# Retuned slot tables for attention row-max, query, key and LN3 work, with the third LN3/Wx chunk handled after the slot loop

A Trainium2 kernel in raw Bass, reviewed for correctness before it was run.

## The reference

~~~python
import numpy as np
import jax
import jax.numpy as jnp
def _softmax(x, axis=-1):
    return jax.nn.softmax(x, axis=axis)
def _gelu(x):
    return jax.nn.gelu(x, approximate=True)
def _silu(x):
    return jax.nn.silu(x)
def _sigmoid(x):
    return jax.nn.sigmoid(x)
def _layernorm(x, axis=-1, eps=1e-05):
    m = jnp.mean(x, axis=axis, keepdims=True)
    v = jnp.var(x, axis=axis, keepdims=True)
    return (x - m) / jnp.sqrt(v + eps)
def _scatter_add(tgt, idx, src, axis=0):
    return tgt.at[idx].add(src)
def _segment_sum(src, seg, n):
    return jax.ops.segment_sum(src, seg, n)
kernel_name = 'mk_conv_attn_hybrid_d2_conv_nchw128_r2_171883'
def setup_inputs(seed: int=0):
    np.random.seed(seed)
    _w = jnp.asarray
    def _rec_inputs():
        import jax
        import jax.numpy as jnp
        _gk = jax.random.key(seed)
        x = -0.0005207 + 1.001 * jax.random.normal(jax.random.fold_in(_gk, 1), (4, 64, 32, 32), jnp.float32)
        return x
    x = _rec_inputs()
    def _L0_conv_setup():
        import jax, jax.numpy as jnp
        import numpy as np
        B, C, H, W = (4, 64, 32, 32)
        MEDIA_C = 32
        key = jax.random.key(seed)
        ks = jax.random.split(key, 5)
        return {'x': jax.random.normal(ks[0], (B, C, H, W), dtype=jnp.float32), 'wq': jax.random.normal(ks[1], (MEDIA_C, C), dtype=jnp.float32) * (1.0 / np.sqrt(C)), 'wk': jax.random.normal(ks[2], (MEDIA_C, C), dtype=jnp.float32) * (1.0 / np.sqrt(C)), 'wv': jax.random.normal(ks[3], (MEDIA_C, C), dtype=jnp.float32) * (1.0 / np.sqrt(C)), 'wo': jax.random.normal(ks[4], (C, MEDIA_C), dtype=jnp.float32) * (1.0 / np.sqrt(MEDIA_C))}
    _L0_conv_all = _L0_conv_setup()
    _L0_conv_in = {k: v for k, v in _L0_conv_all.items() if k in ('wq', 'wk', 'wv', 'wo')}
    del _L0_conv_all
    def _L1_attn_setup():
        import jax, jax.numpy as jnp
        import numpy as np
        NEG_INF = -1e+30
        key = jax.random.key(seed)
        ks = jax.random.split(key, 5)
        B, N, D, H = (4, 1024, 64, 8)
        scale = 0.02
        return {'x': jax.random.normal(ks[0], (B, N, D), dtype=jnp.float32), 'Wq': jax.random.normal(ks[1], (D, D * H), dtype=jnp.float32) * scale, 'Wk': jax.random.normal(ks[2], (D, D * H), dtype=jnp.float32) * scale, 'Wv': jax.random.normal(ks[3], (D, D * H), dtype=jnp.float32) * scale, 'Wo': jax.random.normal(ks[4], (D * H, D), dtype=jnp.float32) * scale}
    _L1_attn_all = _L1_attn_setup()
    _L1_attn_in = {k: v for k, v in _L1_attn_all.items() if k in ('Wq', 'Wk', 'Wv', 'Wo')}
    del _L1_attn_all
    def _L1_ffn_setup():
        import jax, jax.numpy as jnp
        import numpy as np
        BN_EPS = 1e-05
        key = jax.random.key(seed)
        k1, k2, k3 = jax.random.split(key, 3)
        B, T, I, H = (32, 1024, 64, 64)
        x = jax.random.normal(k1, (B, T, I), dtype=jnp.float32)
        W = jax.random.normal(k2, (H, I), dtype=jnp.float32) * (1.0 / np.sqrt(I))
        V = jnp.linalg.qr(jax.random.normal(k3, (H, H), dtype=jnp.float32))[0]
        gamma = jnp.ones((H,), dtype=jnp.float32)
        beta = jnp.zeros((H,), dtype=jnp.float32)
        return {'x': x, 'W': W, 'V': V, 'gamma': gamma, 'beta': beta}
    _L1_ffn_all = _L1_ffn_setup()
    _L1_ffn_in = {k: v for k, v in _L1_ffn_all.items() if k in ('W', 'V', 'gamma', 'beta')}
    del _L1_ffn_all
    return {'x': x, 'L0_conv_wq': _L0_conv_in['wq'], 'L0_conv_wk': _L0_conv_in['wk'], 'L0_conv_wv': _L0_conv_in['wv'], 'L0_conv_wo': _L0_conv_in['wo'], 'L1_attn_Wq': _L1_attn_in['Wq'], 'L1_attn_Wk': _L1_attn_in['Wk'], 'L1_attn_Wv': _L1_attn_in['Wv'], 'L1_attn_Wo': _L1_attn_in['Wo'], 'L1_ffn_W': _L1_ffn_in['W'], 'L1_ffn_V': _L1_ffn_in['V'], 'L1_ffn_gamma': _L1_ffn_in['gamma'], 'L1_ffn_beta': _L1_ffn_in['beta']}
def reference(x, L0_conv_wq, L0_conv_wk, L0_conv_wv, L0_conv_wo, L1_attn_Wq, L1_attn_Wk, L1_attn_Wv, L1_attn_Wo, L1_ffn_W, L1_ffn_V, L1_ffn_gamma, L1_ffn_beta):
    import jax
    import jax.numpy as jnp
    def _L0_conv_ref(x, wq, wk, wv, wo):
        import jax, jax.numpy as jnp
        import numpy as np
        B, C, H, W = (4, 64, 32, 32)
        MEDIA_C = 32
        b, c, h, w = x.shape
        n = h * w
        xf = x.reshape(b, c, n)
        q = jnp.einsum('mc,bcn->bmn', wq, xf)
        k = jnp.einsum('mc,bcn->bmn', wk, xf)
        v = jnp.einsum('mc,bcn->bmn', wv, xf)
        att = jnp.einsum('bmi,bmj->bij', k, q)
        att = jax.nn.softmax(att, axis=2)
        agg = jnp.einsum('bij,bmj->bmi', att, v)
        out = x + jnp.einsum('cm,bmn->bcn', wo, agg).reshape(b, c, h, w)
        return out
    def _L1_attn_ref(x, Wq, Wk, Wv, Wo):
        import jax, jax.numpy as jnp
        import numpy as np
        NEG_INF = -1e+30
        B, N, D = x.shape
        H = Wq.shape[1] // D
        q = (x @ Wq).reshape(B, N, H, D).transpose(0, 2, 1, 3)
        k = (x @ Wk).reshape(B, N, H, D).transpose(0, 2, 1, 3)
        v = (x @ Wv).reshape(B, N, H, D).transpose(0, 2, 1, 3)
        scores = jnp.einsum('bhqd,bhkd->bhqk', q, k) / D ** 0.5
        causal = jnp.triu(jnp.ones((N, N), dtype=bool), k=1)
        scores = jnp.where(causal[None, None], NEG_INF, scores)
        attn = jax.nn.softmax(scores, axis=-1)
        out = jnp.einsum('bhqk,bhkd->bhqd', attn, v)
        out = out.transpose(0, 2, 1, 3).reshape(B, N, H * D)
        return out @ Wo
    def _L1_ffn_ref(x, W, V, gamma, beta):
        import jax, jax.numpy as jnp
        import numpy as np
        BN_EPS = 1e-05
        B, T, H = (x.shape[0], x.shape[1], W.shape[0])
        Wx = jnp.einsum('bti,hi->bth', x, W)
        flat = Wx.reshape(B * T, H)
        mean = jnp.mean(flat, axis=0)
        var = jnp.var(flat, axis=0)
        Wx = ((flat - mean) * jax.lax.rsqrt(var + BN_EPS) * gamma + beta).reshape(B, T, H)
        Vt = V.T
        def step(yt, wx_t):
            yt = jax.nn.sigmoid(wx_t + yt @ Vt)
            return (yt, yt)
        y0 = jnp.zeros((B, H), dtype=Wx.dtype)
        _, ys = jax.lax.scan(step, y0, jnp.swapaxes(Wx, 0, 1))
        return jnp.swapaxes(ys, 0, 1)
    def _gn(v, G=32, eps=1e-05):
        B_, C_, H_, W_ = v.shape
        g = v.reshape(B_, G, C_ // G, H_, W_)
        m = jnp.mean(g, axis=(2, 3, 4), keepdims=True)
        s = jnp.var(g, axis=(2, 3, 4), keepdims=True)
        return ((g - m) / jnp.sqrt(s + eps)).reshape(v.shape)
    def _ln_c(v, eps=1e-06):
        m = jnp.mean(v, axis=1, keepdims=True)
        s = jnp.var(v, axis=1, keepdims=True)
        return (v - m) / jnp.sqrt(s + eps)
    def _ln_t(v, eps=1e-05):
        m = jnp.mean(v, axis=-1, keepdims=True)
        s = jnp.var(v, axis=-1, keepdims=True)
        return (v - m) / jnp.sqrt(s + eps)
    def _to_tokens(v):
        B_, C_, H_, W_ = v.shape
        return v.reshape(B_, C_, H_ * W_).transpose(0, 2, 1)
    def _from_tokens(t, like):
        B_, C_, H_, W_ = like.shape
        return t.transpose(0, 2, 1).reshape(B_, C_, H_, W_)
    x = _L0_conv_ref(x, L0_conv_wq, L0_conv_wk, L0_conv_wv, L0_conv_wo)
    t = _to_tokens(x)
    t = t + _L1_attn_ref(_ln_t(t), L1_attn_Wq, L1_attn_Wk, L1_attn_Wv, L1_attn_Wo)
    t = t + _L1_ffn_ref(_ln_t(t), L1_ffn_W, L1_ffn_V, L1_ffn_gamma, L1_ffn_beta)
    x = _from_tokens(t, x)
    return x
_drawn_inputs = setup_inputs
def setup_inputs(seed=0):
    import zlib
    import numpy as np
    out = dict(_drawn_inputs(seed))
    spreads = {'L1_ffn_gamma': (1.0, 0.6), 'L1_ffn_beta': (0.0, 0.569)}
    factors = {'L1_attn_Wq': 8.0, 'L1_attn_Wk': 8.0, 'L1_attn_Wv': 8.0, 'L1_attn_Wo': 8.0}
    for name, (base, spread) in spreads.items():
        noise = np.random.default_rng([zlib.crc32(name.encode()), seed]).standard_normal(out[name].shape)
        drawn = base * np.exp(spread * noise) if base else spread * noise
        out[name] = jnp.asarray(drawn.astype(out[name].dtype))
    for name, factor in factors.items():
        out[name] = (out[name] * factor).astype(out[name].dtype)
    return out
~~~

## The kernel before

This version passed the check below.

Parts that the change does not touch are left out, as marked.

~~~python
import concourse.bass as bass
from concourse import mybir
from contextlib import ExitStack
B, C, N = 4, 64, 1024
MC = 32
H, D = 8, 64
P = 128
NT = N // P
CW = 512
NC = N // CW
TPC = CW // P
HEADS = B * H
PO = C + 1
CONV_ITEMS, ATTN_ITEMS = NT * NC, 9
PAIRS = H // 2
UNITS = B + B * PAIRS
ITEMS = B * CONV_ITEMS + B * H * ATTN_ITEMS
HALVES = B * NC + B * H * NC
ST_RING, MX_RING, P_RING, E_RING, Q_RING, S_RING = 3, 2, 10, 10, 3, 4
LAG = 6
CONV_WHOLE, ATTN_WHOLE = 4, 6
LN_EPS = 1e-5
HALF_SWEEPS = 5
FULL_SWEEPS = 5
RESIDUAL_LIMIT = 2.0 ** -19
K_IDENT, K_AVG, K_MASK_T, K_MASK_R = 0, 128, 256, 384
CONST_COLS = 512
NEG = -1e30
ATTN_RUNS = [
# ... lines 30 to 33 left out
    [(1, 4, 4, 0)],
    [(2, 4, 4, 0)],
    [(3, 4, 4, 0)],
    [(4, 4, 4, 0)],
    [(5, 5, 3, 0), (7, 7, 1, 3)],
]
SPLIT_ITEM = 2
ATTN_ITEM_OF_HALF = (2, 8)
ATTN_MAXES = [
    ([(3, 0, 4, 0)], 4, 20, 1),
    ([(0, 0, 1, 0), (2, 0, 3, 1)], 1, 3, 1),
    ([(1, 0, 2, 0), (5, 4, 2, 2)], 2, 16, 8),
    ([(4, 0, 4, 0)], 4, 8, 1),
    ([(4, 4, 1, 0), (6, 4, 3, 1)], 1, 11, 1),
    ([(5, 0, 4, 0)], 4, 25, 1),
    ([(6, 0, 4, 0)], 4, 15, 1),
    ([(7, 0, 4, 0)], 4, 28, 1),
    ([(7, 4, 4, 0)], 4, 29, 1),
]
ATTN_MAX_COLS = 32
CONV_PREP = list(range(-12, 4))
ATTN_PREP = [-22 + 2 * (k // 2) for k in range(2 * ATTN_ITEMS)]
ATTN_PREP_1 = [-21 + 2 * (k // 2) for k in range(2 * ATTN_ITEMS)]
PROJECTIONS = ((False, 0), (True, 0), (True, 1), (False, 1))
PROJECT_SLOTS = (-19, -17, -15, -10)
CONV_MAXT_SLOTS, CONV_VALUES_SLOT, CONV_VALUES_SLOT_0 = (-4, 4), -2, 2
QUERY_SLOTS, QUERY_SLOTS_1 = (-30, -26), (-25, -23)
ATTN_MAXT_SLOT, ATTN_VALUES_SLOTS = -4, (-2, 2)
FIRST_SLOT = -12
LN1_GROUPS = ((0, 1), (1, 2), (2, B))
LN1_SLOT, LN1_PACE = (22, 66, 96), (0, 1, 2)
LN1_STEP_SLOTS = ((24, 25, 26), (75, 77, 79), (129, 131, 133))
LN1_APPLY_SLOT = (27, 81, 148, 220)
KEY_SLOTS = ((32, 34), (90, 94), (154, 158), (226, 230))
MATRIX_SLOTS = (8, 10, 24, 26)
LN3_SLOT = (143, 215, 287)
LN3_PAIR_SLOT = 233
LN3_THIRD_SLOT = 305
LN3_TRANSPOSE_SLOTS, WX_SLOTS = (248, 256, 350), (252, 262, 352)
LAST_STATS_SLOT = 346
def first_slot(v):
    return CONV_ITEMS * v if v < B else CONV_ITEMS * B + 2 * ATTN_ITEMS * (v - B)
def unit_of(i):
    return i // CONV_ITEMS if i < CONV_ITEMS * B else B + (i - CONV_ITEMS * B) // (2 * ATTN_ITEMS)
def batch_of(v):
    return v if v < B else (v - B) // PAIRS
def runs_of(i):
    n = i - first_slot(unit_of(i))
    return [(n % NT, n // NT * TPC, TPC, 0)] if unit_of(i) < B else ATTN_RUNS[n // 2]
def value_runs(i):
    v = unit_of(i)
    n = (i - first_slot(v)) // 2
    if v < B or n not in (SPLIT_ITEM, SPLIT_ITEM + 1):
        return [(i, run) for run in runs_of(i)]
    if n == SPLIT_ITEM:
        return [(i, runs_of(i)[0])]
    return [(i - 2, runs_of(i - 2)[1])] + [(i, run) for run in runs_of(i)]
def last_turn(i):
    v = unit_of(i)
    return i + 2 if v >= B and (i - first_slot(v)) // 2 == SPLIT_ITEM else i
# ... lines 94 to 101 left out
CLOSED_BY = [(v, c, 0, first_slot(v) + NT * (c + 1) - 1) for v in range(B) for c in range(NC)] \
# ... lines 103 to 106 left out
def prep_slots(v):
    slots = CONV_PREP if v < B else ATTN_PREP_1 if v == B else ATTN_PREP
    return [first_slot(v) + s for s in slots]
PREPS = sorted((g, v, k) for v in range(UNITS) for k, g in enumerate(prep_slots(v)))
AUXES = sorted(
# ... lines 112 to 117 left out
    + [(first_slot(v) + s, 1, "queries", 2 * v + c) for v in range(B, UNITS)
       for c, s in enumerate(QUERY_SLOTS_1 if v == B else QUERY_SLOTS)]
    + [(first_slot(v) + s, 1, "values", 2 * v + c) for v in range(B, UNITS)
       for c, s in enumerate(ATTN_VALUES_SLOTS)]
    + [(g, 2, "matrix", k) for k, g in enumerate(MATRIX_SLOTS)]
    + [(g, 3, "keys", 2 * b + c) for b in range(B) for c, g in enumerate(KEY_SLOTS[b])]
    + [(g, 4, "ln3_transpose", k) for k, g in enumerate(LN3_TRANSPOSE_SLOTS)]
    + [(g, 4, "wx", k) for k, g in enumerate(WX_SLOTS)]
)
def preps_at(g):
# ... lines 128 to 144 left out
def build(nc, x_cm, x_tm, conv_w, conv_vo, attn_w, ffn, gb, const, out):
    f32, f16, bf16, i32 = mybir.dt.float32, mybir.dt.float16, mybir.dt.bfloat16, mybir.dt.int32
    ALU, ACT, AX = mybir.AluOpType, mybir.ActivationFunctionType, mybir.AxisListType.X
    SCALE = float(D) ** -0.5
    ctx = ExitStack()
    with ctx:
        def sb(name, shape, dt=f32):
            return ctx.enter_context(nc.sbuf_tensor(name, shape, dt))
        def sem(name):
            return ctx.enter_context(nc.semaphore(name))
# ... lines 155 to 207 left out
        xh = sb("ln_out", [P, NT, 2, C])
        xh3 = sb("ln3_tokens", [P, NT * B * C])
        xh3T = sb("ln3_channels", [P, 2 * N])
        t2T = sb("tokens_channels", [P, 2 * CW])
        wx = xc[:, 2 * N:4 * N]
        wx_raw = xc[:, 0:2 * N]
        wx16 = sb("wx_fp16", [P, 2 * N], f16)
        v16 = sb("v_fp16", [P, P], f16)
# ... lines 216 to 219 left out
        zsw = x16[:].bitcast(f32).rearrange("p (k c) -> p k c", k=4)
        bst = sb("bn_stats", [P, 8, 6])
        bmv = sb("bn_mean_var", [P, 2])
        bwk = sb("bn_scratch", [P, 8])
# ... lines 224 to 228 left out
        diff = x16[:].bitcast(f32)
        outt = xh3T
        banks = [ctx.enter_context(nc.psum_tensor(f"bank{i}", [P, CW], f32)) for i in range(8)]
        ST, MX, OT, AUX = banks[0:3], banks[3:5], banks[5:7], banks[7]
        LN_BANKS, WX_BANKS, BN_BANK = (MX[0], OT[1]), (ST[2], AUX), OT[0]
        V_BANKS = [MX[0], MX[1], OT[1], OT[0]]
        T2_BANKS = [ST[0], ST[1], OT[1], MX[1]]
        FLAG_BANK, SEQ_BANK = MX[0], MX[1]
        HW = CW // 2
# ... lines 238 to 264 left out
        s_rstd1 = sem("ln_rstd_ready")
        s_values = sem("values_accumulated")
        s_recip = sem("reciprocal")
        s_scaled = sem("outputs_scaled")
        s_added = sem("outputs_added")
        s_chain = sem("dve_chain")
        s_pool_chain = sem("pool_chain")
        s_xt = sem("ln_out_ready")
        s_xs = sem("attn_keys_split_dma")
        s_rstd3 = sem("ln3_rstd_ready")
        s_l3 = sem("ln3_ready")
        s_l3t = sem("ln3_third_batch_ready")
        s_tr = sem("ln3_transposes_in_psum")
        s_trc = sem("ln3_transposes_copied")
        s_t2 = sem("token_transposes_in_psum")
        s_t2c = sem("token_transposes_copied")
        s_wxp = sem("wx_in_psum")
        s_bn1 = sem("bn_means_local")
        s_bn2 = sem("bn_averages_in_psum")
        s_bn3 = sem("bn_averages_read")
        s_bn5 = sem("bn_affine_ready")
        s_wx = sem("wx_ready")
        s_wx16 = sem("wx16_ready")
        s_v = sem("sweep_products")
        s_z = sem("sweep_pre_activations")
        s_y = sem("sweep_chunks")
        s_df = sem("last_step_chunks")
        s_dm = sem("last_step_max_ready")
        s_dmt = sem("last_step_max_transposed")
        s_flag = sem("flag_ready")
        s_sv = sem("sequential_products")
        s_sz = sem("sequential_pre_activations")
        s_sy = sem("sequential_steps")
        s_out = sem("out_added")
        s_store = sem("out_stored")
        block = ctx.enter_context(nc.Block())
        CHAIN = [0]
        OPENED = set()
        LAST_SLOT = ITEMS + LAG
        FIRST_BANKS = ST[0], ST[1], ST[2], OT[1]
        def chunk(y, k):
            return y[:, k // 2, 1 + (k % 2) * CW:1 + (k % 2 + 1) * CW]
        def of_heads(t, r):
# ... lines 308 to 316 left out
        def wx_parts(k):
            if k < 3:
                return [(slice(k * CW, (k + 1) * CW), wx_raw[:, k * CW:(k + 1) * CW])]
            return [(slice(k * CW + h * HW, k * CW + (h + 1) * HW), WX_BANKS[h][:, 0:HW]) for h in range(2)]
        def pe_split_product(o, stationary, moving):
            nc.tensor.matmul(o, stationary[0], moving[0], start=True, stop=False)
            return nc.tensor.matmul(o, stationary[1], moving[1], start=False, stop=True)
        def pe_conv_prep(m):
            _, v, k = PREPS[m]
            if m >= MX_RING:
                nc.tensor.wait_ge(s_prep_used, m - MX_RING + 1)
            o, q = MX[m % MX_RING], q_hi[v % Q_RING]
            t, part = k // NC, k % NC
            if (t, part) in ((0, 0), (0, 1), (TPC, 0)):
# ... lines 331 to 335 left out
            nc.tensor.matmul(o[:], q[:, t * P:(t + 1) * P], cxs[:, v * N + part * CW:v * N + (part + 1) * CW],
                             start=True, stop=True).then_inc(s_prep, 1)
        def pe_max_masks(m):
            _, v, k = PREPS[m]
            nc.tensor.wait_ge(s_prep_used, m + 2 - MX_RING)
            for r in range(2):
                opened = False
                for t, j0, tiles, at in ATTN_MAXES[k // 2][0]:
                    if j0 + tiles - 1 == t:
                        end = (at + tiles) * P
                        nc.tensor.matmul(MX[(m + r) % MX_RING][:, end - P:end], identbf[:], masks[:, 1, :],
                                         start=not opened, stop=False, skip_group_check=True)
                        opened = True
        def pe_maxes(m):
            _, v, k = PREPS[m]
# ... lines 351 to 356 left out
            for t, j0, tiles, at in runs:
                for r in range(2):
                    last[r] = nc.tensor.matmul(MX[(m + r) % MX_RING][:, at * P:(at + tiles) * P],
                                               q[rows(r), t * P:(t + 1) * P],
                                               xs_hi[rows(r), b * N + j0 * P:b * N + (j0 + tiles) * P],
                                               start=not masked, stop=True, skip_group_check=True)
            for r in range(2):
                last[r].then_inc(s_prep, 1)
        def pe_conv_scores(i):
# ... lines 366 to 371 left out
            nc.tensor.matmul(ST[i % ST_RING][:], cxs[:, v * N + j * P:v * N + (j + 1) * P],
                             q_hi[v % Q_RING][:, t0 * P:(t0 + tiles) * P],
                             start=True, stop=True).then_inc(s_scores, 1)
        def pe_score_masks(i):
            nc.tensor.wait_ge(s_probs, i + 2 - ST_RING)
# ... lines 377 to 401 left out
        def pe_values(i):
# ... lines 403 to 411 left out
            for item, (j, t0, tiles, at) in value_runs(i):
                for k in range(tiles):
# ... lines 414 to 426 left out
                    nc.tensor.matmul(dst, hi, v_hi[v % 2][:, j, r, :], start=opens, stop=False,
                                     skip_group_check=True)
                    nc.tensor.matmul(dst[:, 0:C], hi, v_lo[v % 2][:, j, r, :], start=False, stop=False,
                                     skip_group_check=True)
                    ins = nc.tensor.matmul(dst, lo, v_hi[v % 2][:, j, r, :], start=False, stop=True,
                                           skip_group_check=True)
            ins.then_inc(s_values, 1)
        def pe_transpose(dst, source, k, t):
            g = ((k % 2) * TPC + t) * B * C + (k // 2) * P
            return nc.tensor.transpose(dst[:, t * P:(t + 1) * P], source[:, g:g + P], cst[:, K_IDENT:K_IDENT + P])
        def pe_transposes(dst, source, k):
            for t in range(TPC):
                ins = pe_transpose(dst, source, k, t)
# ... lines 440 to 445 left out
        def pe_aux(m):
# ... lines 447 to 449 left out
            if what == "conv_matrix":
                nc.tensor.wait_ge(s_cvo, 16)
                ins = nc.tensor.matmul(AUX[:, 0:C], cvo[:, 0:P], cvo[:, P:P + C], start=True, stop=True)
            elif what == "max_transpose_half":
                nc.tensor.wait_ge(s_rowmax, k + 1)
# ... lines 455 to 483 left out
            elif what == "matrix":
                if k == 0:
                    nc.tensor.wait_ge(s_w, 16)
                    nc.tensor.wait_ge(s_wt, 3)
                r = C * (k % 2)
                for pair in range(H // 2):
                    if k < 2:
                        ins = nc.tensor.matmul(AUX[:, pair * C:(pair + 1) * C], wqT[r:r + C, pair, :],
                                               wkT[r:r + C, pair, 0:C], start=True, stop=True)
                    else:
                        ins = nc.tensor.matmul(AUX[:, pair * C:(pair + 1) * C], wvT[r:r + C, pair, :],
                                               wo[r:r + C, pair, :], start=True, stop=True)
            elif what == "keys":
                if k % 2 == 0:
                    nc.tensor.wait_ge(s_xt, k // 2 + 1)
                for t in range(TPC):
                    ins = nc.tensor.transpose(AUX[:, t * P:(t + 1) * P],
                                              xh[:, k % 2 * TPC + t, :, :].rearrange("p a c -> p (a c)"),
                                              cst[:, K_IDENT:K_IDENT + P])
            elif what == "ln3_transpose":
                nc.tensor.wait_ge(s_l3, k + 1)
                if k == 2:
                    nc.tensor.wait_ge(s_l3t, 1)
                ins = pe_transposes(AUX, xh3, k)
            elif what == "wx":
                if k == 0:
                    nc.tensor.wait_ge(s_ffn, 32)
                ins = nc.tensor.matmul(AUX[:], ffn_w[:, 0, :], xh3T[:, k * CW:(k + 1) * CW], start=True, stop=True)
            ins.then_inc(s_aux, 1)
        @block.tensor
        def _(pe):
            pe.wait_ge(s_cws, 1)
            for k in range(4):
                if k % 2 == 0:
                    pe.wait_ge(s_x16, k // 2 + 1)
                pe_project(FIRST_BANKS[k], k).then_inc(s_first, 1)
            pe_aux(0)
            for g in range(FIRST_SLOT, LAST_SLOT):
                if g == CONV_MAXT_SLOTS[0]:
                    pe.wait_ge(s_cst, 16)
                if g == LAG:
                    pe.wait_ge(s_init, 2)
                for i in TURNS_AT.get(g, ()):
                    pe_values(i)
                for m in auxes_at(g):
                    pe_aux(m)
                preps, items = preps_at(g), items_at(g)
                pairs = [ms[0] for ms in preps if len(ms) == 2]
                singles = [ms[0] for ms in preps if len(ms) == 1]
                for m in singles[:1]:
                    pe_conv_prep(m)
                if len(items) == 1:
                    pe_conv_scores(g)
                for m in singles[1:]:
                    pe_conv_prep(m)
                for m in pairs:
                    pe_max_masks(m)
                if len(items) == 2:
                    pe_score_masks(g)
                for m in pairs:
                    pe_maxes(m)
                if len(items) == 2:
                    pe_scores(g)
            pe.wait_ge(s_l3t, 2)
            for t in range(TPC):
                pe.wait_ge(s_l3, 4 + t)
                ins = pe_transpose(LN_BANKS[t // 2], xh3, 3, t)
                if t % 2:
                    ins.then_inc(s_tr, 1)
            pe.wait_ge(s_aux_used, len(AUXES))
            for h in range(2):
                pe.wait_ge(s_trc, h + 1)
                nc.tensor.matmul(WX_BANKS[h][:, 0:HW], ffn_w[:, 0, :], xh3T[:, 3 * CW + h * HW:3 * CW + (h + 1) * HW],
                                 start=True, stop=True).then_inc(s_wxp, 1)
            for k in (3, 2):
                pe_transposes(T2_BANKS[k], tok, k).then_inc(s_t2, 1)
            pe.wait_ge(s_bn1, 1)
            nc.tensor.matmul(BN_BANK[:, 0:2], cst[:, K_AVG:K_AVG + P], bmv[:], start=True, stop=True) \
                .then_inc(s_bn2, 1)
            for k in range(2):
                pe_transposes(T2_BANKS[k], tok, k).then_inc(s_t2, 1)
            pe.wait_ge(s_bn3, 1)
            pe.wait_ge(s_t2c, 2)
            for w in range(HALF_SWEEPS):
                for k in range(4):
                    if w == 0:
                        pe.wait_ge(s_wx16, k + 1)
                    pe.wait_ge(s_y, 4 * w + k + 1)
                    yp = y16[w % 2][:, k // 2, (k % 2) * CW:(k % 2) * CW + CW]
                    nc.tensor.matmul(V_BANKS[k][:], ident16[:], wx16[:, k * CW:(k + 1) * CW], start=True, stop=False)
                    nc.tensor.matmul(V_BANKS[k][:], v16[:], yp, start=False, stop=True).then_inc(s_v, 1)
            for w in range(FULL_SWEEPS):
                for k in range(4):
                    pe.wait_ge(s_y, 4 * (HALF_SWEEPS + w) + k + 1)
                    yp = y32[w % 2][:, k // 2, (k % 2) * CW:(k % 2) * CW + CW]
                    nc.tensor.matmul(V_BANKS[k][:], ffn_w[:, 1, :], yp, start=True, stop=True).then_inc(s_v, 1)
            pe.wait_ge(s_dm, 1)
            nc.tensor.transpose(FLAG_BANK[0:1, 0:P], dmax[:, 4:5], cst[:, K_IDENT:K_IDENT + P]).then_inc(s_dmt, 1)
            pe.wait_ge(s_flag, 1)
            f = pe.value_load(flag[0:1, 0:1], min_val=0, max_val=1)
            yl = y32[FULL_SWEEPS % 2]
            with pe.If(f > 0):
                with pe.Fori(0, N) as t:
                    pe.wait_ge(s_sy, t + 1)
                    nc.tensor.matmul(SEQ_BANK[:, 0:2], ffn_w[:, 1, :],
                                     yl[:, :, bass.ds(t, 1)].rearrange("p a b -> p (a b)"),
                                     start=True, stop=True).then_inc(s_sv, 1)
        def act_item(i):
            nc.scalar.wait_ge(s_scores, i + 1)
            if i >= E_RING and whole(i - E_RING):
                nc.scalar.wait_ge(s_values, last_turn(i - E_RING) + 1)
            elif i >= E_RING:
                nc.scalar.wait_ge(s_rest, rests(i - E_RING))
            o, scale = ST[i % ST_RING], 1.0 if unit_of(i) < B else SCALE
            ins = nc.scalar.activation(e32[:, i % E_RING, :], o[:], ACT.Exp, scale=scale)
            if not whole(i):
# ... lines 600 to 603 left out
        def act_project(o, k):
            v, (is_key, c) = k // 4, PROJECTIONS[k % 4]
            if is_key:
                return nc.scalar.activation(cxs[:, v * N + c * CW:v * N + (c + 1) * CW], o[:], ACT.Identity,
                                            bias=one[:])
            return nc.scalar.activation(q_hi[v % Q_RING][:, c * CW:(c + 1) * CW], o[:], ACT.Copy)
        def act_aux(m):
            _, _, what, k = AUXES[m]
# ... lines 612 to 614 left out
            if what == "conv_matrix":
                nc.scalar.activation(wov_hi[:], AUX[:, 0:C], ACT.Copy).then_inc(s_aux_cast, 1)
            elif what == "project":
                act_project(AUX, k).then_inc(s_aux_cast, 1)
            elif what == "conv_values":
                if k >= 2:
                    nc.scalar.wait_ge(s_values, first_slot(k - 1))
                x = AUX[:].rearrange("p (t c) -> p t c", c=C)
                nc.scalar.activation(v32[k % 2][:, :, 0, 0:C], x, ACT.Copy)
                nc.scalar.activation(v_hi[k % 2][:, :, 0, 0:C], x, ACT.Copy).then_inc(s_aux_cast, 1)
            elif what == "values":
                v, c = k // 2, k % 2
                nc.scalar.wait_ge(s_values, first_slot(v - 1))
                x, tiles = AUX[:].rearrange("p (t r c) -> p t r c", r=2, c=C), slice(c * TPC, (c + 1) * TPC)
                nc.scalar.activation(v32[v % 2][:, tiles, :, 0:C], x, ACT.Copy)
                nc.scalar.activation(v_hi[v % 2][:, tiles, :, 0:C], x, ACT.Copy).then_inc(s_aux_cast, 1)
            elif what == "queries":
                nc.scalar.activation(q_hi[k // 2 % Q_RING][:, k % 2 * CW:(k % 2 + 1) * CW], AUX[:],
                                     ACT.Copy).then_inc(s_aux_cast, 1)
            elif what == "matrix":
                nc.scalar.activation(of_heads(a_hi if k < 2 else pr_hi, k % 2), aux_by_pair(),
                                     ACT.Copy).then_inc(s_aux_cast, 1)
            elif what == "keys":
                nc.scalar.activation(xs_hi[:, k * CW:(k + 1) * CW], AUX[:], ACT.Copy).then_inc(s_aux_cast, 1)
            elif what == "ln3_transpose":
                nc.scalar.activation(xh3T[:, k * CW:(k + 1) * CW], AUX[:], ACT.Copy).then_inc(s_aux_used, 1)
            else:
                nc.scalar.activation(wx_raw[:, k * CW:(k + 1) * CW], AUX[:], ACT.Copy).then_inc(s_aux_used, 1)
        @block.scalar
        def _(act):
            act.dma_start(xc[C:P, 0:CW], x_cm[0][:, 0:CW]).then_inc(s_x[0], 16)
            act.dma_start(xc[C:P, CW:N], x_cm[0][:, CW:N]).then_inc(s_x_later, 16)
            act.dma_start(cst[:], const).then_inc(s_cst, 16)
            act.dma_start(aw[:].rearrange("p w g c -> p (w g c)"), attn_w).then_inc(s_w, 16)
            act.wait_ge(s_one, 1)
            nc.scalar.activation(act_table[:], one[:], ACT.Exp)
            for k in range(4):
                act.wait_ge(s_first, k + 1)
                act_project(FIRST_BANKS[k], k).then_inc(s_first_cast, 1)
            act_aux(0)
            for g in range(FIRST_SLOT, LAST_SLOT):
                for m in auxes_at(g):
                    act_aux(m)
                for i in items_at(g):
                    act_item(i)
            nc.scalar.activation(act_table[:], cst[:, 0:1], ACT.Sigmoid)
            for h in range(2):
                act.wait_ge(s_tr, h + 1)
                nc.scalar.activation(xh3T[:, 3 * CW + h * HW:3 * CW + (h + 1) * HW], LN_BANKS[h][:, (2 * h) * P:(2 * h + 2) * P],
                                     ACT.Copy).then_inc(s_trc, 1)
            for k in (3, 2):
                act.wait_ge(s_t2, 4 - k)
                nc.scalar.activation(t2T[:, (k - 2) * CW:(k - 1) * CW], T2_BANKS[k][:], ACT.Copy).then_inc(s_t2c, 1)
            act.wait_ge(s_bn5, 1)
            for k in range(4):
                for cols, src in wx_parts(k):
                    ins = nc.scalar.activation(y16[0][:, k // 2, 1 + cols.start - k // 2 * N:1 + cols.stop - k // 2 * N],
                                               src, ACT.Sigmoid, scale=bwk[:, 5:6], bias=bwk[:, 6:7])
                ins.then_inc(s_y, 1)
            for w in range(HALF_SWEEPS):
                dst = y16[(w + 1) % 2] if w < HALF_SWEEPS - 1 else y32[0]
                for k in range(4):
                    act.wait_ge(s_v, 4 * w + k + 1)
                    if w >= 1:
                        act.wait_ge(s_v, min(4 * w + k + 1, 4 * (w - 1) + k + 2))
                    nc.scalar.activation(dst[:, k // 2, 1 + (k % 2) * CW:1 + (k % 2) * CW + CW],
                                         V_BANKS[k][:], ACT.Sigmoid).then_inc(s_y, 1)
            for w in range(FULL_SWEEPS):
                dst = y32[(w + 1) % 2]
                for k in range(4):
                    act.wait_ge(s_z, 4 * w + k + 1)
                    nc.scalar.activation(dst[:, k // 2, 1 + (k % 2) * CW:1 + (k % 2) * CW + CW],
                                         zsw[:, k, :], ACT.Sigmoid).then_inc(s_y, 1)
            act.wait_ge(s_flag, 1)
            f = act.value_load(flag[0:1, 0:1], min_val=0, max_val=1)
            yl = y32[FULL_SWEEPS % 2]
            with act.If(f > 0):
                with act.Fori(0, N) as t:
                    act.wait_ge(s_sz, t + 1)
                    nc.scalar.activation(yl[:, :, bass.ds(t + 1, 1)].rearrange("p a b -> p (a b)"), zseq[:],
                                         ACT.Sigmoid).then_inc(s_sy, 1)
        def dve_prep(m):
            _, v, k = PREPS[m]
            o = MX[m % MX_RING]
            nc.vector.wait_ge(s_prep, m + 1)
            if v < B:
# ... lines 701 to 826 left out
        def dve_norms(g):
# ... lines 828 to 848 left out
            if g == LAST_STATS_SLOT + 5:
                x, y, mean, scale = ln3_views_of_half(0, B - 1, B)
                link(nc.vector.tensor_tensor(out=y, in0=x, in1=mean, op=ALU.subtract))
                nc.vector.tensor_tensor(out=y, in0=y, in1=scale, op=ALU.mult).then_inc(s_l3, 1)
        def last_stats(c):
            for t in range(c * TPC, (c + 1) * TPC):
                ins = nc.vector.bn_stats(stats3[:, t, :], tok[:, (t * B + B - 1) * C:(t + 1) * B * C])
            link(ins)
            for t in range(c * TPC, (c + 1) * TPC):
# ... lines 858 to 860 left out
        def _(dve):
            link(nc.vector.memset(one[:], 0.0))
            nc.vector.memset(one[0:1, :], 1.0).then_inc(s_one, 1)
            dve.wait_ge(s_cw, 16)
            link(nc.vector.tensor_copy(cw_hi[:], cw[:]))
            nc.vector.tensor_tensor(out=cw_lo[:], in0=cw[:], in1=cw_hi[:], op=ALU.subtract).then_inc(s_cws, 1)
            for h, loaded in enumerate((s_x[0], s_x_later)):
                cols = slice(h * CW, (h + 1) * CW)
                dve.wait_ge(loaded, 32)
                link(nc.vector.tensor_copy(x16[:, cols], xc[:, cols]))
                nc.vector.tensor_tensor(out=x16[C:P, cols], in0=xc[C:P, cols], in1=x16[C:P, cols],
# ... lines 872 to 880 left out
            for g in range(FIRST_SLOT, LAST_SLOT):
# ... lines 882 to 896 left out
                            dve_rowmax_half(v, c)
                for v in range(B, UNITS):
                    if g == prep_slots(v)[-1]:
                        dve_rowmax(v)
                for m in auxes_at(g):
                    dve_aux(m)
                dve_norms(g)
            dve.wait_ge(s_added, HALVES - 1)
            dve.wait_ge(s_scaled, HALVES)
            dst = tok3[:, TPC:NT, (B - 1) * C:B * C]
            link(nc.vector.tensor_tensor(out=dst, in0=scaled[:, (HALVES - 1) % S_RING, :, :], in1=dst, op=ALU.add))
            last_stats(1)
            for step in range(4):
                ln3_rstd(step, B - 1, B, TPC, NT)
            for t in range(TPC, NT):
                n = t * B + B - 1
                nc.vector.tensor_scalar(xh3[:, n * C:(n + 1) * C], tok[:, n * C:(n + 1) * C], mv[:, n, 0:1],
                                        rstd[:, n:n + 1], ALU.subtract, ALU.mult).then_inc(s_l3, 1)
            for i in range(2):
                nc.vector.memset(y32[i][:, :, 0:1], 0.0)
            nc.vector.tensor_copy(v16[:], ffn_w[:, 1, :])
            dve.wait_ge(s_wxp, 1)
            nc.vector.bn_stats(bst[:, 6, :], WX_BANKS[0][:, 0:HW])
            dve.wait_ge(s_wxp, 2)
            link(nc.vector.bn_stats(bst[:, 7, :], WX_BANKS[1][:, 0:HW]))
            nc.vector.bn_aggr(bmv[:], bst[:].rearrange("p k c -> p (k c)")).then_inc(s_bn1, 1)
            dve.wait_ge(s_bn1, 1)
            dve.wait_ge(s_bn2, 1)
            avg = BN_BANK
            nc.vector.tensor_copy(bwk[:, 0:1], avg[:, 0:1])
            nc.vector.tensor_tensor(out=bwk[:, 1:2], in0=bmv[:, 0:1], in1=avg[:, 0:1], op=ALU.subtract)
            nc.vector.tensor_scalar_add(bwk[:, 2:3], avg[:, 1:2], 1e-5).then_inc(s_bn3, 1)
            dve.wait_ge(s_bn3, 1)
            link(nc.vector.scalar_tensor_tensor(out=bwk[:, 3:4], in0=bwk[:, 1:2], scalar=bwk[:, 1:2], in1=bwk[:, 2:3],
                                                op0=ALU.mult, op1=ALU.add))
            r, t = bwk[:, 4:5], bwk[:, 7:8]
            nc.vector.tensor_scalar(bwk[:, 2:3], bwk[:, 3:4], -0.5, None, ALU.mult)
            dve_rsqrt_start(r, bwk[:, 3:4])
            for _ in range(3):
                link(nc.vector.scalar_tensor_tensor(out=t, in0=r, scalar=r, in1=bwk[:, 2:3],
                                                    op0=ALU.mult, op1=ALU.mult))
                link(nc.vector.scalar_tensor_tensor(out=r, in0=t, scalar=1.5, in1=r, op0=ALU.add, op1=ALU.mult))
            link(nc.vector.tensor_tensor(out=bwk[:, 5:6], in0=bwk[:, 4:5], in1=gbt[:, 0:1], op=ALU.mult))
            link(nc.vector.tensor_tensor(out=bwk[:, 7:8], in0=bwk[:, 5:6], in1=bwk[:, 0:1], op=ALU.mult))
            nc.vector.tensor_tensor(out=bwk[:, 6:7], in0=gbt[:, 1:2], in1=bwk[:, 7:8],
                                    op=ALU.subtract).then_inc(s_bn5, 1)
            dve.wait_ge(s_bn5, 1)
            for dst, done in ((wx16, s_wx16), (wx, s_wx)):
                for k in range(4):
                    if k == 3 and dst is wx16:
                        dve.wait_ge(s_y, 4)
                    for cols, src in wx_parts(k):
                        ins = nc.vector.tensor_scalar(dst[:, cols], src, bwk[:, 5:6], bwk[:, 6:7], ALU.mult, ALU.add)
                    ins.then_inc(done, 1)
            ya, yb = y32[(FULL_SWEEPS - 1) % 2], y32[FULL_SWEEPS % 2]
            ALL = 4 * (HALF_SWEEPS + FULL_SWEEPS)
# ... lines 953 to 955 left out
            def step_max(k):
                dve.wait_ge(s_df, k + 1)
                return nc.vector.tensor_reduce(out=dmax[:, k:k + 1], in_=diff[:, k * CW:(k + 1) * CW], axis=AX,
                                               op=ALU.max, apply_absolute_value=True)
            dve.wait_ge(s_wx, 4)
            dve.wait_ge(s_t2, 4)
            dve.wait_ge(s_t2c, 2)
            for w in range(FULL_SWEEPS):
                for k in range(4):
                    dve.wait_ge(s_v, 4 * (HALF_SWEEPS + w) + k + 1)
                    if w:
                        dve.wait_ge(s_y, 4 * (HALF_SWEEPS + w) + k + 1)
                    nc.vector.tensor_tensor(out=zsw[:, k, :], in0=V_BANKS[k][:], in1=wx[:, k * CW:(k + 1) * CW],
                                            op=ALU.add).then_inc(s_z, 1)
                    if w == FULL_SWEEPS - 1 and k == 2:
                        dve.wait_ge(s_y, ALL + 1)
                        out_add(0)
            step_max(0)
            for k in range(1, 4):
                dve.wait_ge(s_y, ALL + k + 1)
                out_add(k)
                ins = step_max(k)
            link(ins)
            nc.vector.reduce_max(dmax[:, 4:5], dmax[:, 0:4], AX).then_inc(s_dm, 1)
            dve.wait_ge(s_dmt, 1)
            link(nc.vector.reduce_max(dmax[0:1, 5:6], FLAG_BANK[0:1, 0:P], AX))
            nc.vector.tensor_scalar(flag[0:1, 0:1], dmax[0:1, 5:6], RESIDUAL_LIMIT, None, ALU.is_gt).then_inc(s_flag, 1)
            dve.wait_ge(s_flag, 1)
            f = dve.value_load(flag[0:1, 0:1], min_val=0, max_val=1)
            with dve.If(f > 0):
                nc.vector.memset(diff[:, 0:1], 0.0).then_inc(s_sy, 1)
                wx2 = wx[:].rearrange("p (a n) -> p a n", a=2)
                with dve.Fori(0, N) as t:
                    dve.wait_ge(s_sv, t + 1)
                    nc.vector.tensor_tensor(out=zseq[:], in0=SEQ_BANK[:, 0:2],
                                            in1=wx2[:, :, bass.ds(t, 1)].rearrange("p a b -> p (a b)"),
                                            op=ALU.add).then_inc(s_sz, 1)
                dve.wait_ge(s_sy, N + 1)
                dve.wait_ge(s_store, 4 * 16)
                for k in range(4):
                    out_add(k)
# ... lines 997 to 1015 left out
        POOL_STEPS = [0]
# ... lines 1017 to 1083 left out
        def _(sp):
# ... lines 1085 to 1091 left out
            sp.dma_start(tok[:], x_tm).then_inc(s_tok, 16)
            sp.dma_start(ffn_w[:], ffn).then_inc(s_ffn, 16)
            sp.dma_start(gbt[:], gb).then_inc(s_ffn, 16)
            for m, (_, _, what, k) in enumerate(AUXES):
# ... lines 1096 to 1123 left out
AUX_OF = {(what, k): m for m, (_, _, what, k) in enumerate(AUXES)}
SPLIT_AUXES = ("project", "conv_matrix", "conv_values", "values", "queries", "matrix", "keys")
AUX_CASTS_BY = [sum(what in SPLIT_AUXES for _, _, what, _ in AUXES[:m + 1])
                for m in range(len(AUXES))]
TURNS_AT, HALVES_AT = {}, {}
# ... lines 1129 to 1136 left out
def kernel(x, L0_conv_wq, L0_conv_wk, L0_conv_wv, L0_conv_wo, L1_attn_Wq, L1_attn_Wk, L1_attn_Wv, L1_attn_Wo,
# ... lines 1138 to 1146 left out
    for i, w in enumerate((L0_conv_wq, L0_conv_wk)):
        for part in range(1, 4):
            conv_w[:, i, part * MC:(part + 1) * MC] = np.tile(np.asarray(w).T, (2, 1))
# ... lines 1150 to 1156 left out
    gb = np.stack([np.tile(np.asarray(L1_ffn_gamma), 2), np.tile(np.asarray(L1_ffn_beta), 2)], axis=1)
# ... lines 1158 to 1167 left out
    aps = {k: nc.dram_tensor(f"in_{k}", v.shape, mybir.dt.from_np(v.dtype), kind="ExternalInput").ap()
           for k, v in arrays.items()}
    out = nc.dram_tensor("out", (B * C, N), mybir.dt.float32, kind="ExternalOutput").ap()
# ... lines 1171 to 1174 left out
~~~

## The change

The change issues attention row-max products and queries two slots earlier, moves LN3 statistics four slots later, and refits keys, LN3 transposes and Wx products into free AUX slots. The third LN3 chunk needs batch 3, which finishes only at the end, so its transpose and Wx product leave the loop where they held up the tensor queue. They now run in the tail through the idle banks `MX[1]` and `ST[0]`. A new semaphore `s_wxc` announces the copied chunk to the BatchNorm statistics and to the later user of `ST[0]`.

~~~diff
--- before.py
+++ after.py
@@ -51,26 +51,26 @@
     ([(7, 4, 4, 0)], 4, 29, 1),
 ]
 ATTN_MAX_COLS = 32
 CONV_PREP = list(range(-12, 4))
-ATTN_PREP = [-22 + 2 * (k // 2) for k in range(2 * ATTN_ITEMS)]
-ATTN_PREP_1 = [-21 + 2 * (k // 2) for k in range(2 * ATTN_ITEMS)]
+ATTN_PREP = [-24 + 2 * (k // 2) for k in range(2 * ATTN_ITEMS)]
+ATTN_PREP_1 = [-23 + 2 * (k // 2) for k in range(2 * ATTN_ITEMS)]
 PROJECTIONS = ((False, 0), (True, 0), (True, 1), (False, 1))
 PROJECT_SLOTS = (-19, -17, -15, -10)
 CONV_MAXT_SLOTS, CONV_VALUES_SLOT, CONV_VALUES_SLOT_0 = (-4, 4), -2, 2
-QUERY_SLOTS, QUERY_SLOTS_1 = (-30, -26), (-25, -23)
+QUERY_SLOTS, QUERY_SLOTS_1 = (-32, -28), (-27, -25)
 ATTN_MAXT_SLOT, ATTN_VALUES_SLOTS = -4, (-2, 2)
 FIRST_SLOT = -12
 LN1_GROUPS = ((0, 1), (1, 2), (2, B))
 LN1_SLOT, LN1_PACE = (22, 66, 96), (0, 1, 2)
 LN1_STEP_SLOTS = ((24, 25, 26), (75, 77, 79), (129, 131, 133))
 LN1_APPLY_SLOT = (27, 81, 148, 220)
-KEY_SLOTS = ((32, 34), (90, 94), (154, 158), (226, 230))
+KEY_SLOTS = ((32, 34), (88, 92), (154, 160), (226, 232))
 MATRIX_SLOTS = (8, 10, 24, 26)
-LN3_SLOT = (143, 215, 287)
-LN3_PAIR_SLOT = 233
-LN3_THIRD_SLOT = 305
-LN3_TRANSPOSE_SLOTS, WX_SLOTS = (248, 256, 350), (252, 262, 352)
+LN3_SLOT = (147, 219, 291)
+LN3_PAIR_SLOT = 237
+LN3_THIRD_SLOT = 309
+LN3_TRANSPOSE_SLOTS, WX_SLOTS = (250, 256), (254, 262)
 LAST_STATS_SLOT = 346
 def first_slot(v):
     return CONV_ITEMS * v if v < B else CONV_ITEMS * B + 2 * ATTN_ITEMS * (v - B)
 def unit_of(i):
@@ -282,8 +282,9 @@
         s_bn1 = sem("bn_means_local")
         s_bn2 = sem("bn_averages_in_psum")
         s_bn3 = sem("bn_averages_read")
         s_bn5 = sem("bn_affine_ready")
+        s_wxc = sem("wx_third_chunk_copied")
         s_wx = sem("wx_ready")
         s_wx16 = sem("wx16_ready")
         s_v = sem("sweep_products")
         s_z = sem("sweep_pre_activations")
@@ -501,10 +502,8 @@
                                               xh[:, k % 2 * TPC + t, :, :].rearrange("p a c -> p (a c)"),
                                               cst[:, K_IDENT:K_IDENT + P])
             elif what == "ln3_transpose":
                 nc.tensor.wait_ge(s_l3, k + 1)
-                if k == 2:
-                    nc.tensor.wait_ge(s_l3t, 1)
                 ins = pe_transposes(AUX, xh3, k)
             elif what == "wx":
                 if k == 0:
                     nc.tensor.wait_ge(s_ffn, 32)
@@ -544,23 +543,28 @@
                     pe_maxes(m)
                 if len(items) == 2:
                     pe_scores(g)
             pe.wait_ge(s_l3t, 2)
+            pe.wait_ge(s_l3, 3)
+            pe_transposes(MX[1], xh3, 2).then_inc(s_tr, 1)
+            pe.wait_ge(s_trc, 1)
+            nc.tensor.matmul(ST[0][:], ffn_w[:, 0, :], xh3T[:, 2 * CW:3 * CW], start=True, stop=True).then_inc(s_wxp, 1)
             for t in range(TPC):
                 pe.wait_ge(s_l3, 4 + t)
                 ins = pe_transpose(LN_BANKS[t // 2], xh3, 3, t)
                 if t % 2:
                     ins.then_inc(s_tr, 1)
             pe.wait_ge(s_aux_used, len(AUXES))
             for h in range(2):
-                pe.wait_ge(s_trc, h + 1)
+                pe.wait_ge(s_trc, h + 2)
                 nc.tensor.matmul(WX_BANKS[h][:, 0:HW], ffn_w[:, 0, :], xh3T[:, 3 * CW + h * HW:3 * CW + (h + 1) * HW],
                                  start=True, stop=True).then_inc(s_wxp, 1)
             for k in (3, 2):
                 pe_transposes(T2_BANKS[k], tok, k).then_inc(s_t2, 1)
             pe.wait_ge(s_bn1, 1)
             nc.tensor.matmul(BN_BANK[:, 0:2], cst[:, K_AVG:K_AVG + P], bmv[:], start=True, stop=True) \
                 .then_inc(s_bn2, 1)
+            pe.wait_ge(s_wxc, 1)
             for k in range(2):
                 pe_transposes(T2_BANKS[k], tok, k).then_inc(s_t2, 1)
             pe.wait_ge(s_bn3, 1)
             pe.wait_ge(s_t2c, 2)
@@ -657,10 +661,14 @@
                     act_aux(m)
                 for i in items_at(g):
                     act_item(i)
             nc.scalar.activation(act_table[:], cst[:, 0:1], ACT.Sigmoid)
+            act.wait_ge(s_tr, 1)
+            nc.scalar.activation(xh3T[:, 2 * CW:3 * CW], MX[1][:], ACT.Copy).then_inc(s_trc, 1)
+            act.wait_ge(s_wxp, 1)
+            nc.scalar.activation(wx_raw[:, 2 * CW:3 * CW], ST[0][:], ACT.Copy).then_inc(s_wxc, 1)
             for h in range(2):
-                act.wait_ge(s_tr, h + 1)
+                act.wait_ge(s_tr, h + 2)
                 nc.scalar.activation(xh3T[:, 3 * CW + h * HW:3 * CW + (h + 1) * HW], LN_BANKS[h][:, (2 * h) * P:(2 * h + 2) * P],
                                      ACT.Copy).then_inc(s_trc, 1)
             for k in (3, 2):
                 act.wait_ge(s_t2, 4 - k)
@@ -914,11 +922,14 @@
                                         rstd[:, n:n + 1], ALU.subtract, ALU.mult).then_inc(s_l3, 1)
             for i in range(2):
                 nc.vector.memset(y32[i][:, :, 0:1], 0.0)
             nc.vector.tensor_copy(v16[:], ffn_w[:, 1, :])
-            dve.wait_ge(s_wxp, 1)
+            dve.wait_ge(s_wxc, 1)
+            for h in (4, 5):
+                nc.vector.bn_stats(bst[:, h, :], wx_raw[:, h * HW:(h + 1) * HW])
+            dve.wait_ge(s_wxp, 2)
             nc.vector.bn_stats(bst[:, 6, :], WX_BANKS[0][:, 0:HW])
-            dve.wait_ge(s_wxp, 2)
+            dve.wait_ge(s_wxp, 3)
             link(nc.vector.bn_stats(bst[:, 7, :], WX_BANKS[1][:, 0:HW]))
             nc.vector.bn_aggr(bmv[:], bst[:].rearrange("p k c -> p (k c)")).then_inc(s_bn1, 1)
             dve.wait_ge(s_bn1, 1)
             dve.wait_ge(s_bn2, 1)
~~~

## The check

The check is the build for the chip, then a run in the instruction-level simulator with its race detector on. The run must end, and the outputs must be finite and agree with the reference within bounds. The ways it can end:

A. it passes
B. a data race: two accesses to the same memory (SBUF, PSUM or DRAM) that nothing orders, a PSUM bank conflict among them
C. a semaphore race: a wait that different increments can meet, or an increment or clear that is not ordered with a wait and can change what the wait sees
D. deadlock or hang: instructions wait on each other for ever, whether the build finds the cycle, the simulator stops, or the run times out
E. NaN or inf turns up in an output or on the way
F. wrong values: finite, but they differ from the reference by more than the check allows
G. a read of memory that was never written or still holds another tile's data, or an access out of bounds
H. the build refuses the kernel: no space, an operand or instruction that the hardware rules do not allow, or a check of the builder such as low-precision accumulation
I. the chip stops the program with an error

## The review, before the run

**Tail semaphores.**
- `s_tr` rises to 1 for chunk 2, then to 2 and 3 at t=1 and t=3. ACT waits for 1, then `h + 2` = 2, 3.
- `s_trc` rises to 1, 2, 3 on ACT. PE waits for 1, then 2, 3.
- `s_wxp` rises to 1 (`ST[0]`), then 2 and 3 (`WX_BANKS`). ACT waits for 1 and DVE for 2 and 3.
- `s_wxc` has one increment, waited on by DVE and PE.

In the code shown, each of these has a single incrementing engine and every consumer is renumbered.

**Tail order.** PE waits `s_l3t` 2 and `s_l3` 3. DVE supplies the third `s_l3` at slot 351, independent of the new work. PE transposes, ACT copies, PE multiplies, ACT copies. DVE reaches `wait_ge(s_wxc, 1)` only after issuing `s_l3` 4 to 7, which PE needs next. There is no cycle.

**`MX[1]`.** The last pair preps are at 334-24+16 = 326. DVE reads them before the last `s_rowmax` and before `s_l3` reaches 3. `T2_BANKS[3]` rewrites the bank only after PE has waited `s_trc` for ACT's copy. Safe.

**`ST[0]`.** Item 351 uses it (351 % 3 = 0). PE's last value turn, at slot 356, consumes probabilities derived from that exp, so ACT's read is over. `T2_BANKS[0]` is the same bank and sits behind `pe.wait_ge(s_wxc, 1)`. Safe. `WX_BANKS`, `LN_BANKS` and `BN_BANK` are different banks.

**BatchNorm statistics.** `h * HW` for h = 4, 5 covers columns 1024 to 1535, exactly chunk 2 of `wx_raw`. `bst` rows 4 and 5 replace the pair the removed aux presumably filled. The linked row 7 follows them in DVE order, so `bn_aggr` sees all eight. ACT's later read of chunk 2 is ordered through `s_bn5`.

**AUX sharing.** `len(AUXES)` and `AUX_OF` are derived, so dropping two entries adjusts the counts. Modulo 18 from slot 64, queries fall on 4 and 8, max transposes on 14, values on 16 and 2. Keys fall on 6/10, 0/6 and 0/6. LN3 and Wx fall on 6, 12, 10, 0. None collide. Slots 37, 38, 39 hold query, projection, query, one each.

**`q_hi` ring of 3.** Unit 4 writes at 37; unit 1 last scored at 31. Unit 5 writes at 50 after unit 2's 47. Unit 6 writes at 68 after unit 3's 63. Later units write 32 slots ahead, while unit v-3 ended about 37 ahead. PE order plus `s_aux` orders the cast after those reads.

**Row-max storage.** Preps now start two slots before the previous unit's max transpose, where they used to share its slot. `ATTN_MAXES` suggests 32 partial columns that DVE itself reduces, so PE would read only the reduced result. That result is rewritten at -8, long after the transpose at -22. Unit 4 ends at 57 and unit 5 starts at 58, so attention units do not overlap. Pair indices near unit 3 remain even (first m = 54).

**Keys.** Batch 1 now has 7 slots after its LN1 apply (81 to 88). Batches 0 and 2 run with 5 and 6. `xh` is rewritten at 148 and 220, after key slots 92 and 160.

**Numerics.** The operations and fp32 operands for chunk 2 are unchanged. Its transposes and product fully write their banks before ACT reads.

**Least trusted place.** `LN3_PAIR_SLOT` moves by 4 while the first transpose moves by 2 and the second not at all. Slack falls from 15 to 13 and from 23 to 19 slots. If an apply step ran past the PE slot that waits for it, PE would block and DVE would starve on preps. The visible last-batch pattern takes about 5 slots from statistics to apply, so 13 looks sufficient. `LN3_THIRD_SLOT` 309 still leaves 49 slots before the loop ends. A left-out reference to a third `wx` entry would fail the build, but the visible consumers are table-driven.

Chances: A 81%, B 6%, C 1%, D 6%, E 1%, F 2%, G 1%, H 2%, I 0%.

Forecast: A

## The result

The version passed the check.

## An earlier try

An earlier version of this change deadlocked:

~~~text
DeadlockException: Deadlock detected!
simulate(): machine quiescent with 16 timeline(s) still parked — deadlock:
  core 0 I-11046: parked on SemWait { wait: SyncWait { sync_type: semaphore, id: 120, ant_name: Some("prep_in_psum"), wait_mode: sem_ge_imm, wait_value: Some(273), wait_reg: None }, receive_overhead_ns: 7 }
  core 0 I-11048: parked on DeviceAcquire { device: Engine { engine: DVE, component: WAIT_STAGE }, role: OTHER, parts: DeviceParts { mask: 65535, mode: 0 } }
  core 0 I-11050: parked on DeviceAcquire { device: Engine { engine: DVE, component: WAIT_STAGE }, role: OTHER, parts: DeviceParts { mask: 65535, mode: 0 } }
  core 0 I-11052: parked on DeviceAcquire { device: Engine { engine: DVE, component: WAIT_STAGE }, role: OTHER, parts: DeviceParts { mask: 65535, mode: 0 } }
  core 0 I-11054: parked on DeviceAcquire { device: Engine { engine: DVE, component: WAIT_STAGE }, role: OTHER, parts: DeviceParts { mask: 65535, mode: 0 } }
  core 0 I-11056: parked on DeviceAcquire { device: Engine { engine: DVE, component: WAIT_STAGE }, role: OTHER, parts: DeviceParts { mask: 65535, mode: 0 } }
[cut]
~~~

From that version to this one:

~~~diff
--- before.py
+++ after.py
@@ -46,35 +46,35 @@
     ([(4, 0, 4, 0)], 4, 8, 1),
     ([(4, 4, 1, 0), (6, 4, 3, 1)], 1, 11, 1),
     ([(5, 0, 4, 0)], 4, 25, 1),
     ([(6, 0, 4, 0)], 4, 15, 1),
     ([(7, 0, 4, 0)], 4, 28, 1),
     ([(7, 4, 4, 0)], 4, 29, 1),
 ]
 ATTN_MAX_COLS = 32
 CONV_PREP = list(range(-12, 4))
-ATTN_PREP = [-22 + 2 * (k // 2) for k in range(2 * ATTN_ITEMS)]
-ATTN_PREP_1 = [-21 + 2 * (k // 2) for k in range(2 * ATTN_ITEMS)]
+ATTN_PREP = [-24 + 2 * (k // 2) for k in range(2 * ATTN_ITEMS)]
+ATTN_PREP_1 = [-23 + 2 * (k // 2) for k in range(2 * ATTN_ITEMS)]
 PROJECTIONS = ((False, 0), (True, 0), (True, 1), (False, 1))
 PROJECT_SLOTS = (-19, -17, -15, -10)
 CONV_MAXT_SLOTS, CONV_VALUES_SLOT, CONV_VALUES_SLOT_0 = (-4, 4), -2, 2
-QUERY_SLOTS, QUERY_SLOTS_1 = (-30, -26), (-25, -23)
+QUERY_SLOTS, QUERY_SLOTS_1 = (-32, -28), (-27, -25)
 ATTN_MAXT_SLOT, ATTN_VALUES_SLOTS = -4, (-2, 2)
 FIRST_SLOT = -12
 LN1_GROUPS = ((0, 1), (1, 2), (2, B))
 LN1_SLOT, LN1_PACE = (22, 66, 96), (0, 1, 2)
 LN1_STEP_SLOTS = ((24, 25, 26), (75, 77, 79), (129, 131, 133))
 LN1_APPLY_SLOT = (27, 81, 148, 220)
-KEY_SLOTS = ((32, 34), (90, 94), (154, 158), (226, 230))
+KEY_SLOTS = ((32, 34), (88, 92), (154, 160), (226, 232))
 MATRIX_SLOTS = (8, 10, 24, 26)
-LN3_SLOT = (143, 215, 287)
-LN3_PAIR_SLOT = 233
-LN3_THIRD_SLOT = 305
+LN3_SLOT = (147, 219, 291)
+LN3_PAIR_SLOT = 237
+LN3_THIRD_SLOT = 309
 LN3_TRANSPOSE_SLOTS, WX_SLOTS = (250, 256), (254, 262)
 LAST_STATS_SLOT = 346
 def first_slot(v):
     return CONV_ITEMS * v if v < B else CONV_ITEMS * B + 2 * ATTN_ITEMS * (v - B)
 def unit_of(i):
     return i // CONV_ITEMS if i < CONV_ITEMS * B else B + (i - CONV_ITEMS * B) // (2 * ATTN_ITEMS)
 def batch_of(v):
     return v if v < B else (v - B) // PAIRS
 def runs_of(i):
~~~

## Which parts matter

Each of these was run through the same check:

- the change without its part at lines 548 to 548 (from `for t in range(TPC):`) of the kernel before: deadlocked ("DeadlockException: Deadlock detected! / simulate(): machine quiescent with 61 timeline(s) still parked — deadlock: /   core 0 I-11519: parked on SemWait { wait: SyncWait { sync_type: semaphore, id: 151, ant_name: Some("wx_third_chunk_copied"), wait_mode: sem_ge_imm, wait_value: Some(1), wait_reg: None }, receive_overhead_ns: 7 }")
- the change without its part at lines 555 to 563 (from `pe.wait_ge(s_trc, h + 1)`) of the kernel before: failed with a data race ("RaceCondition: Single-core race (core 0) / READ(ln3_channels) without proper synchronization with prior op WRITE(ln3_channels) which is Activation instruction #786, but this READ is only synchronized with Activation instructions through #784. / Prior Instruction I-9588 : ACT Activation wait:S[ln3_transposes_in_psum]>=2 out=[dt.float32@ln3_channels_set+1536:[[2048, 128], [1, 256]]] in=[dt.float32@bank3_set:[[512, 128], [1, 256]], 0, 1, 0] func=ActivationFunctionType.Copy  update:S[ln3_transposes_copied]++1")
- the change without its part at lines 661 to 920 (from `for h in range(2):`) of the kernel before: read memory that it had not written, or went out of bounds ("RuntimeError: Attempt to read data for sbuf tensor ln3_channels (id: 72) accessed memory that's uninitialized")

## Why

**AUX slots.** The earlier try decides this point. It already had `LN3_TRANSPOSE_SLOTS, WX_SLOTS = (250, 256), (254, 262)`, but queries still sat at -30 and -26. It deadlocked with an instruction, evidently on DVE, parked on `prep_in_psum` >= 273, which is the wait for prep m = 272.

That prep can be placed. All 64 convolution preps sort before it, leaving 208 = 11 * 18 + 10, so it is k = 10 of unit 15. `first_slot(15)` = 262, and 262 - 22 + 10 = 250. Unit 16 starts at 280, so its first query was at 280 - 30 = 250 as well. Slot 250 therefore held a query, `ln3_transpose` 0 and this prep pair.

In code order, PE runs `pe_aux(m)` for every aux of a slot before that slot's `pe_maxes(m)`. The second aux shares the one bank `AUX` with the query, so PE must wait until the query's bank is released. For queries ACT signals only `s_aux_cast`, so the release appears to come from `dve_aux`, whose body is left out. DVE calls it late in slot 250, and, as far as the printed part of its loop shows, was parked before it on the prep that PE issues after the aux. PE waits for DVE's release and DVE waits for PE's prep.

A late `s_l3` does not explain the stop. The passing parent gave the first transpose 248 - 233 = 15 slots after `LN3_PAIR_SLOT`, and the earlier try gave it 17.

Now queries fall on 4 and 8 modulo 18 from slot 64, while 250 and 254 fall on 6 and 10. The key slots had to follow. The old 158 and 230 both reduce to 4 and the old 90 to 8, and each would have met a query. Nine prep pairs two slots apart fill every even slot through most of the attention part, so any such meeting there shares its slot with a prep. The half-moved tables with only the keys left behind were not run.

**Renumbered counts.** Chunk 2 takes the first count of `s_tr`, `s_trc` and `s_wxp`. With lines 555 to 563 left unchanged, PE's `h + 1` for h = 0 is met by chunk 2's copy. The detector reported the read of `ln3_channels` at column 1536 = 3 * CW, ordered only through Activation #784 while the writer is #786. `pe.wait_ge(s_trc, h + 2)` closes that.

**Producer and copier.** Without the PE block at line 548, ACT's `wait_ge(s_tr, 1)` is met by the chunk 3 transposes. ACT then raises `s_trc` to 1 and waits for `s_wxp` 1. PE comes next to its wait for `s_trc` 2, which stands before its first remaining `s_wxp` increment. ACT cannot reach its second `s_trc` increment, and the run stopped with DVE's wait on `wx_third_chunk_copied`. Without the ACT and DVE parts, nothing writes columns `2 * CW:3 * CW` of `xh3T`, and the product read them uninitialised.

**Banks.** `MX[1]` is rewritten for `T2_BANKS[3]` only after PE has passed `s_trc` 2 and 3, both later than ACT's copy of it. `ST[0]` is rewritten for `T2_BANKS[0]` after `pe.wait_ge(s_wxc, 1)`. DVE also waits for `s_wxc` before it raises `s_bn1`, which PE waits for first, so that order stands on two lines.

**Not settled.** No run removed the PE wait on `s_wxc` alone: the run without lines 555 to 563 dropped it too, but the race above came first. The slots moved together, so the LN3 shift of 4 was not tested separately. No timing is shown.

## On a chip

No chip run is shown, so PSUM behaviour there stays open: the PSUM page of the Trainium skill says that two engines meeting in one bank and quadrant are not arbitrated and end in an error, often with wrong data. `MX[1]` and `ST[0]` now pass between PE and ACT in the tail, and by the code shown it is semaphores, such as those named above, that keep those accesses apart.

## The review in hindsight

The forecast was right. The step that decided it is the slot arithmetic under AUX sharing: "Modulo 18 from slot 64, queries fall on 4 and 8", ending in "None collide." The earlier try failed on exactly that table, with a query and an LN3 transpose both at slot 250. The tail counts were also worked out correctly, and two of the runs with a part left out failed where those counts would go wrong.

One real weakness is the ranking. The review called the shrinking slack after `LN3_PAIR_SLOT` the least trusted place, and gave the collision check one paragraph without saying what a collision would cost. The order in `block.tensor`, auxes before preps, with one `AUX` bank, indicates that a shared slot with a prep in it can stop the machine, so the aux table deserved at least as much distrust; the slack was not tested separately.

## What to carry to other kernels

When a static slot table is retuned, reduce every entry that uses the same single buffer to one period and look for two in the same slot. Then follow each engine's order inside that slot, since a second use that waits for a release may stand before the work the releasing engine needs first. When a new first user joins a counting semaphore, renumber every later wait: here an old wait value was met by the new increment, and the run without the renumbering failed as a race.
